# A change to a kernel

A Trainium2 kernel in raw Bass. Each change is traced through the code before it is run; then its result is given, and at the end why.

## The inputs

From the reference program:

~~~python
kernel_name = 'mk_gnn_preln_d2_gnn_r32_4d8591'
~~~

The reference program's inputs, by name, type and shape:

~~~text
x: float32 [50000, 128]
src: int32 [50000]
dst: int32 [50000]
edge_type_130: int32 [50000]
edge_weight: float32 [50000]
L0_gnn_W_in: float32 [128, 128]
L0_gnn_b_in: float32 [128]
L0_gnn_W1: float32 [128, 128]
L0_gnn_att1_src: float32 [4, 32]
L0_gnn_att1_dst: float32 [4, 32]
L0_gnn_bias1: float32 [128]
L0_gnn_W2: float32 [128, 128]
L0_gnn_att2_src: float32 [4, 32]
L0_gnn_att2_dst: float32 [4, 32]
L0_gnn_bias2: float32 [128]
L0_gnn_g1: float32 [128]
L0_gnn_be1: float32 [128]
L0_gnn_g2: float32 [128]
L0_gnn_be2: float32 [128]
L0_gnn_Wo1: float32 [128, 128]
L0_gnn_bo1: float32 [128]
L0_gnn_Wo2: float32 [128, 128]
L0_gnn_bo2: float32 [128]
L0_gnn_w_hop: float32 [128]
L0_gnn_W_out: float32 [128, 128]
L0_gnn_b_out: float32 [128]
L1_gnn_rel_emb: float32 [130, 128]
L1_gnn_neigh_w: float32 [128, 128]
L1_gnn_gamma: float32 [128]
L1_gnn_beta: float32 [128]
~~~

## The kernel

This version passes the check below. Parts that the changes do not touch are left out, as marked.

~~~python
from contextlib import ExitStack
import numpy as np
import concourse.bass as bass
from concourse import mybir
F32 = mybir.dt.float32
I32 = mybir.dt.int32
ALU = mybir.AluOpType
ACT = mybir.ActivationFunctionType
AX = mybir.AxisListType
N = 50000
C = 128
H = 4
D = C // H
A = 4
POOL_SETUP = 14
SL = 3
# ... lines 17 to 22 stand in the diff
GW = C + 2 * H
PW = C + 2 * H
HW = C + 1
CW = 3 * HW + 1
# ... lines 27 to 30 left out
ODE_STEPS = 4
DT = 1.0 / ODE_STEPS
class Steps:
    def __init__(self, eng, sem, i=None, per_iteration=0, base=0):
        self.eng, self.sem, self.i, self.per, self.base, self.n = eng, sem, i, per_iteration, base, 0
# ... lines 36 to 41 left out
    def wait(self):
        self.eng.wait_ge(self.sem, self.value())
# ... lines 44 to 46 left out
class Phase:
# ... lines 48 to 59 left out
    def sems(self, name, n=SL):
        return [self.sem(f"{name}{s}") for s in range(n)]
    def sb(self, name, shape, dt=F32):
        return self.stack.enter_context(self.nc.sbuf_tensor(f"{self.tag}_{name}", shape, dt))
    def sbs(self, name, shape, dt=F32, n=SL):
        return [self.sb(f"{name}{s}", shape, dt) for s in range(n)]
    def ps(self, name):
        return self.stack.enter_context(self.nc.psum_tensor(f"{self.tag}_{name}", [128, 512], F32))
    def pss(self, name, n=SL):
        return [self.ps(f"{name}{s}") for s in range(n)]
    def block(self):
        self.stack.callback(self.clear)
        return self.stack.enter_context(self.nc.Block())
class Pace:
    def __init__(self, eng, sem):
# ... lines 75 to 83 stand in the diff
def row(v):
    return v.rearrange("(a n) -> a n", a=1)
VECTORS = ("b_in", "g1", "be1", "g2", "be2", "bo1", "bo2", "gamma", "beta", "w_hop")
WEIGHTS = ("W_in", "Wo1", "Wo2", "W_out", "W1", "W2")
def setup(nc, t, d, r):
    with Phase(nc, "su") as ph:
# ... lines 90 to 93 left out
        zeroed = ph.sem("zeroed")
# ... lines 95 to 110 left out
        stored = ph.sem("stored")
        dsti = ph.sb("dsti", [128, EC], I32)
        dstf = ph.sb("dstf", [128, EC + 1])
        nd = ph.sb("nd", [128, 1], I32)
        isl = ph.sb("isl", [128, EC])
        ones_e = ph.sb("ones_e", [128, EC])
        real = ph.sb("real", [128, EC])
        sidf = ph.sb("sidf", [128, EC])
        sidx = ph.sb("sidx", [128, EC], I32)
# ... lines 120 to 125 stand in the diff
        half = ph.sb("half", [128, 4])
        asd = [ph.sb(f"asd{l}", [128, 2 * H]) for l in range(2)]
        raw = ph.sb("raw", [128, 6, 128])
# ... lines 129 to 150 left out
                                  d[k][h:h + 1, :].rearrange("a n -> n a")))
        @block.sync
        def _(sp):
# ... lines 154 to 160 stand in the diff
            for name, lo, w in (("pg", 0, PW), ("pc", PW, CW), ("p1", PW, HW + 1), ("p2", PW, HW + 1), ("pl", PW + CW, LW)):
                sp.dma_start(t[name][NULL:NULL + 1, :], nrow[:, lo:lo + w]).then_inc(stored, 16)
# ... lines 163 to 175 stand in the diff
            st.link(nc.gpsimd.memset(nrow[:, :], 0.0))
            nc.gpsimd.memset(nrow[:, C + H:PW], -BIG).then_inc(zeroed, 1)
            nc.gpsimd.memset(nrow[:, PW + CW + C:PW + CW + C + 1], 1.0).then_inc(zeroed, 1)
            st.link(nc.gpsimd.memset(r["ident"][:, :], 0.0))
            st.link(nc.gpsimd.affine_select(out=r["ident"][:, :], in_=r["ident"][:, :], compare_op=ALU.not_equal,
# ... lines 181 to 185 left out
            st.done(nc.gpsimd.iota(eidx[:, :], pattern=[[1, EC]], base=0, channel_multiplier=EC))
# ... lines 187 to 199 left out
        def _(pe):
            ident = r["ident"]
# ... lines 202 to 226 left out
            nc.tensor.matmul(pa[:, 0:128], wbt[:, :], r["Wa"][:, :], start=True, stop=True)
            nc.tensor.matmul(pa[:, 128:129], r["Wa"][:, :], r["bo2"][:, :], start=True, stop=True).then_inc(m_done, 1)
        @block.vector
        def _(dve):
# ... lines 231 to 253 left out
            v_.tensor_copy(dfb[:, 1, :], dstf[:, EC - 1:EC].broadcast_to([128, 128])).then_inc(ends_ready, 1)
# ... lines 255 to 270 left out
            v_.memset(u[:, :], float(1.0 / np.sqrt(np.float32(C)))).then_inc(uv_ready, 1)
# ... lines 272 to 285 left out
            for o, src, m in ((r["W_in"], raw[:, 0, :], 0), (r["Wa"], raw[:, 1, :], 1), (r["Wb"], raw[:, 2, :], 2),
                              (wbt, wt[:, 2, :], 2), (r["W_out"], raw[:, 3, :], 3)):
                v_.tensor_scalar(o[:, :], src, rn[:, m:m + 1], None, ALU.mult).then_inc(scaled, 1)
            dve.wait_ge(m_done, 1)
            st.link(v_.tensor_copy(r["WbWa"][:, :], pa[:, 0:128]))
            st.link(v_.tensor_copy(vec[:, :], pa[:, 128:129]))
            for k in range(2 * ODE_STEPS + 1):
                st.link(v_.scalar_tensor_tensor(r["tanh_bias"][:, k:k + 1], vec[:, :], k * DT / 2, r["bo1"][:, :],
# ... lines 294 to 313 stand in the diff
def over(v, n):
    return v.unsqueeze(3).broadcast_to(list(v.shape) + [n])
class Norms:
# ... lines 317 to 321 left out
    def measure(self, nc, st, pace, rows, s):
        for a in range(A):
            last = nc.vector.bn_stats(self.stats[:, s * A + a, :], rows[:, a, :])
# ... lines 325 to 330 left out
        v_ = nc.vector
# ... lines 332 to 355 left out
def node_in(nc, t, d, r):
    with Phase(nc, "ni") as ph:
# ... lines 358 to 368 left out
        stored = ph.sems("stored")
# ... lines 370 to 380 left out
        pt = ph.pss("pt")
# ... lines 382 to 385 left out
        def _(sp):
            def load_x(i, s):
                sp.dma_start(x[s][:, :, :].rearrange("p a c -> p (a c)"), node_rows(d["x"], i, s)).then_inc(x_in[s], 16)
            def load_idx(i, s):
                sp.dma_start(sidx[s][:, :], edge_columns(t["sidx"], i, s)).then_inc(idx_in[s], 16)
                sp.dma_start(eidx[s][:, :], edge_columns(t["eidx"], i, s)).then_inc(idx_in[s], 16)
            def store(i, s):
                sp.dma_start(node_rows(t["g"], i, s), g[s][:, :, :].rearrange("p a c -> p (a c)")).then_inc(stored[s], 16)
                sp.dma_start(node_rows(t["ed"], i, s), ed[s][:, :, :].rearrange("p a c -> p (a c)")).then_inc(stored[s], 16)
            def body(i):
                seen, used = value(sp, i + 1), value(sp, i * 64 + 64)
                if not isinstance(i, int):
                    before, was = sp.snap(i), sp.snap(i - 1)
                    for s in range(SL):
                        sp.wait_ge(g_ready[s], before)
# ... lines 401 to 422 left out
            def body(i):
                for s in range(SL):
                    pool.wait_ge(idx_in[s], i * 32 + 32)
                    pace.tick()
                    for a in range(A):
                        nc.gpsimd.indirect_dma_start(out=t["last_edge"], out_offset=at(sidx[s][:, a:a + 1]),
                                                     in_=eidx[s][:, a:a + 1], in_offset=None).then_inc(scattered[s], 16)
# ... lines 430 to 452 left out
        def _(pe):
            def body(i):
# ... lines 455 to 459 left out
                        last = nc.tensor.transpose(pt[s][:, a * 128:(a + 1) * 128], xn[s][:, a, :], r["ident"][:, :])
                    last.then_inc(turned[s], 1)
                for s in range(SL):
                    pe.wait_ge(relu_done[s], i + 1)
                    nc.tensor.matmul(pt[s][:, :], r["W_in"][:, :], xt[s][:, :], start=True, stop=True).then_inc(h_done[s], 1)
# ... lines 465 to 471 left out
        def _(act):
            def body(i):
                for s in range(SL):
                    act.wait_ge(turned[s], i + 1)
                    nc.scalar.activation(xt[s][:, :], pt[s][:, :], ACT.Relu).then_inc(relu_done[s], 1)
                for s in range(SL):
                    act.wait_ge(h_done[s], i + 1)
                    nc.scalar.activation(ht[s][:, :], pt[s][:, :], ACT.Gelu_apprx_tanh,
                                         bias=r["b_in"][:, 0:1]).then_inc(gelu_done[s], 1)
# ... lines 481 to 514 left out
def gat_edges(nc, t, d, r, tag, g_name, ed_name):
    with Phase(nc, tag) as ph:
# ... lines 517 to 523 left out
        stored = ph.sems("stored")
        srci = ph.sbs("srci", [128, A], I32)
        dsti = ph.sbs("dsti", [128, A], I32)
        rows = ph.sbs("rows", [128, A, GW])
# ... lines 528 to 530 left out
        arg = ph.sbs("arg", [128, 2, A, H])
# ... lines 532 to 538 left out
        def _(sp):
# ... lines 540 to 542 left out
            def store(i, s):
                sp.dma_start(edge_rows(t["pg"], i, s), out[s][:, :, :]).then_inc(stored[s], 16)
# ... lines 545 to 575 left out
            def body(i):
                for s in range(SL):
                    act.wait_ge(arg_ready[s], i + 1)
                    nc.scalar.activation(wts[s][:, :, :, :], arg[s][:, :, :, :], ACT.Exp).then_inc(exp_done[s], 1)
            rounds(act, body)
        @block.vector
        def _(dve):
            v_ = nc.vector
            before = out[SL - 1]
# ... lines 585 to 587 left out
            def body(i):
                st = Steps(dve, step, i, K)
                for s in range(SL):
# ... lines 591 to 616 left out
                    for a in range(A):
                        was = prev[:, 0:C] if a == 0 else o[:, a - 1, 0:C]
# ... lines 619 to 631 left out
def softmax_fix(nc, t, d, r, tag, name, heads, width):
    per = C // heads
    sums, tops = C, C + heads
    with Phase(nc, tag) as ph:
# ... lines 636 to 648 left out
        arg = ph.sb("arg", [128, heads, 128])
# ... lines 650 to 673 left out
                    last = nc.tensor.matmul(p[:, h * 128:(h + 1) * 128], mb[:, h, :], r["ident"][:, :], start=True, stop=True)
# ... lines 675 to 728 left out
    v_ = nc.vector
# ... lines 730 to 736 left out
    v_ = nc.vector
# ... lines 738 to 751 left out
def gat_nodes(nc, t, d, r, layer):
    own_rows, gain, shift = (("g", "g1", "be1"), ("g2", "g2", "be2"))[layer - 1]
    project_next = layer == 1
    with Phase(nc, f"gn{layer}") as ph:
# ... lines 756 to 768 left out
        stored = ph.sems("stored")
# ... lines 770 to 775 left out
        arg = ph.sbs("arg", [128, 2, A, H])
# ... lines 777 to 782 left out
        pt = ph.pss("pt")
# ... lines 784 to 789 left out
        def _(sp):
            def load_idx(i, s):
                sp.dma_start(idx[s][:, :], node_rows(t["last_edge"][0:NP, :], i, s)).then_inc(idx_in[s], 16)
            def load_own(i, s):
                sp.dma_start(own[s][:, :, :].rearrange("p a c -> p (a c)"), node_rows(t[own_rows], i, s)).then_inc(own_in[s], 16)
            def store(i, s):
                if project_next:
                    sp.dma_start(node_rows(t["g2"], i, s), g[s][:, :, :].rearrange("p a c -> p (a c)")).then_inc(stored[s], 16)
                    sp.dma_start(node_rows(t["ed2"], i, s), ed[s][:, :, :].rearrange("p a c -> p (a c)")).then_inc(stored[s], 16)
                else:
                    sp.dma_start(turned_rows(t["y0"], i, s), ht[s][:, :]).then_inc(stored[s], 16)
            result = g_ready if project_next else ht_ready
            def body(i):
# ... lines 803 to 806 left out
                if not isinstance(i, int):
                    before, was = sp.snap(i), sp.snap(i - 1)
                    for s in range(SL):
                        sp.wait_ge(result[s], before)
# ... lines 811 to 829 left out
            def body(i):
                for s in range(SL):
                    pool.wait_ge(idx_in[s], i * 16 + 16)
                    if not isinstance(i, int):
                        pool.wait_ge(mixed[s], i)
                    pace.tick()
                    gather_rows(nc, near[s], t["pg"][0:EP + 1, :], idx[s], near_in[s])
# ... lines 837 to 876 left out
                        last = nc.tensor.transpose(pt[s][:, a * 128:(a + 1) * 128], y[s][:, a, :], r["ident"][:, :])
# ... lines 878 to 887 left out
        def _(act):
            def body(i):
                for s in range(SL):
                    act.wait_ge(arg_ready[s], i + 1)
                    nc.scalar.activation(f[s][:, :, :, :], arg[s][:, :, :, :], ACT.Exp).then_inc(exp_done[s], 1)
# ... lines 893 to 895 left out
                for s in range(SL):
                    act.wait_ge(turned[s], i + 1)
                    if not isinstance(i, int) and not project_next:
                        act.wait_ge(stored[s], i * 16)
                    nc.scalar.activation(ht[s][:, :], pt[s][:, :], ACT.Identity, bias=r[shift][:, 0:1],
                                         scale=r[gain][:, 0:1]).then_inc(ht_ready[s], 1)
# ... lines 902 to 989 stand in the diff
            def look_up(i, e):
                s, a = e // A, e % A
                if a == 0:
                    pool.wait_ge(srci_in[s], i * 16 + 16)
                    if not isinstance(i, int):
                        pool.wait_ge(look_out[s], i * 16)
# ... lines 996 to 1126 stand in the diff
    stores = 1 if k == 3 else 2
    with Phase(nc, f"h{k}") as ph:
        idx_in = ph.sems("idx_in")
        rows_in = ph.sems("rows_in")
# ... lines 1131 to 1133 left out
        stored = ph.sems("stored")
        pool_pace = ph.sem("pool_pace")
        idx = ph.sbs("idx", [128, A], I32)
        rows = ph.sbs("rows", [128, A, width])
# ... lines 1138 to 1143 left out
        def _(sp):
            def load(i, s):
                sp.dma_start(idx[s][:, :], edge_columns(index, i, s)).then_inc(idx_in[s], 16)
            def store(i, s):
                lo = (k - 1) * HW
                if k < 3:
                    sp.dma_start(edge_rows(t[f"p{k}"], i, s), out[s][:, :, :]).then_inc(stored[s], 16)
                    sp.dma_start(edge_rows(t["pc"], i, s, lo, lo + HW), out[s][:, :, 0:HW]).then_inc(stored[s], 16)
                else:
                    sp.dma_start(edge_rows(t["pc"], i, s, lo, CW), out[s][:, :, :]).then_inc(stored[s], 16)
# ... lines 1154 to 1169 left out
            def body(i):
                for s in range(SL):
                    if not isinstance(i, int):
                        pool.wait_ge(row_ready[s], i)
                    pool.wait_ge(idx_in[s], i * 16 + 16)
                    pace.tick()
                    gather_rows(nc, rows[s], source, idx[s], rows_in[s])
            rounds(pool, body)
        @block.vector
        def _(dve):
# ... lines 1180 to 1182 left out
            def body(i):
                st = Steps(dve, step, i, K)
                for s in range(SL):
# ... lines 1186 to 1198 left out
                    for a in range(A):
                        was = prev[:, 0:HW] if a == 0 else o[:, a - 1, 0:HW]
# ... lines 1201 to 1209 left out
def hop_fix(nc, t, d, r, k):
    name, width = (("p1", HW + 1), ("p2", HW + 1), ("pc", CW))[k - 1]
    with Phase(nc, f"hf{k}") as ph:
# ... lines 1213 to 1221 left out
        def _(pe):
            nc.tensor.matmul(pc[:, 0:HW + 1], r["carry"][:, :], r["tail"][:, 0:HW + 1], start=True, stop=True).then_inc(summed, 1)
# ... lines 1224 to 1242 left out
def hop_nodes(nc, t, d, r):
    with Phase(nc, "hn") as ph:
# ... lines 1245 to 1270 left out
        arg = ph.sbs("arg", [128, A, 4])
# ... lines 1272 to 1278 left out
        pt = ph.pss("pt")
# ... lines 1280 to 1284 left out
        def _(sp):
# ... lines 1286 to 1295 left out
            def body(i, more=True):
                gathered, used = value(sp, i * 64 + 64), value(sp, i + 1)
                before, was = (0, 0) if isinstance(i, int) and i == 0 else (value(sp, i), value(sp, i - 1))
# ... lines 1299 to 1332 left out
            def body(i):
                for s in range(SL):
                    pool.wait_ge(idx_in[s], i * 16 + 16)
                    if not isinstance(i, int):
                        pool.wait_ge(weighted[s], i)
                    pace.tick()
                    gather_rows(nc, near[s], t["pc"][0:EP + 1, :], idx[s], near_in[s])
# ... lines 1340 to 1406 left out
                            last = nc.tensor.matmul(pt[s][:, a * 128:(a + 1) * 128], part[s][:, a, k, :], r["ident"][:, :],
                                                    start=(k == 0), stop=(k == 3))
# ... lines 1409 to 1442 left out
def relation_edges(nc, t, d, r):
    with Phase(nc, "re") as ph:
# ... lines 1445 to 1454 left out
        stored = ph.sems("stored")
        pool_pace = ph.sem("pool_pace")
        srci = ph.sbs("srci", [128, A], I32)
# ... lines 1458 to 1466 left out
        arg = ph.sbs("arg", [128, 2, A])
# ... lines 1468 to 1473 left out
        def _(sp):
# ... lines 1475 to 1482 left out
            def store(i, s):
                sp.dma_start(edge_rows(t["pl"], i, s), out[s][:, :, :]).then_inc(stored[s], 16)
# ... lines 1485 to 1500 left out
            def body(i):
                for s in range(SL):
                    if not isinstance(i, int):
                        pool.wait_ge(row_ready[s], i)
                    pool.wait_ge(idx_in[s], i * 32 + 32)
                    pace.tick()
                    gather_rows(nc, hs[s], t["h2"], srci[s], rows_in[s])
                    gather_rows(nc, hd[s], t["h2"], dsti[s], rows_in[s])
# ... lines 1509 to 1511 left out
            def body(i):
                for s in range(SL):
                    pe.wait_ge(hot_ready[s], i * 2 + 2)
                    for a in range(A):
                        o, c = pr[s][:, a * 128:(a + 1) * 128], slice(a * 128, (a + 1) * 128)
                        nc.tensor.matmul(o, hot_a[s][:, c], r["rel_a"][:, :], start=True, stop=False)
                        last = nc.tensor.matmul(o, hot_b[s][:, c], r["rel_b"][:, :], start=False, stop=True)
                    last.then_inc(rel_done[s], 1)
# ... lines 1520 to 1522 left out
            def body(i):
                for s in range(SL):
                    act.wait_ge(arg_ready[s], i + 1)
                    nc.scalar.activation(wts[s][:, :, :], arg[s][:, :, :], ACT.Exp).then_inc(exp_done[s], 1)
            rounds(act, body)
        @block.vector
        def _(dve):
# ... lines 1530 to 1533 left out
            def body(i):
# ... lines 1535 to 1540 left out
                for s in range(SL):
# ... lines 1542 to 1560 left out
                    for a in range(A):
                        was = prev[:, 0:C] if a == 0 else o[:, a - 1, 0:C]
# ... lines 1563 to 1571 left out
def norm_nodes(nc, t, d, r):
    with Phase(nc, "nn") as ph:
# ... lines 1574 to 1581 left out
        h_ready = ph.sems("h_ready")
        stored = ph.sems("stored")
# ... lines 1584 to 1587 left out
        end = ph.sem("end")
# ... lines 1589 to 1598 left out
        pt = ph.pss("pt")
# ... lines 1600 to 1603 left out
        def _(sp):
            def load(i, s):
                sp.dma_start(idx[s][:, :], node_rows(t["last_edge"][0:NP, :], i, s)).then_inc(idx_in[s], 16)
            def store(i, s):
                g = i * SL + s
                o = t["ht"][g] if isinstance(g, int) else t["ht"][bass.ds(g, 1)].rearrange("o p f -> (o p) f")
                sp.dma_start(o, ht[s][:, :]).then_inc(stored[s], 16)
# ... lines 1611 to 1628 left out
            def body(i):
                for s in range(SL):
                    pool.wait_ge(idx_in[s], i * 16 + 16)
                    if not isinstance(i, int):
                        pool.wait_ge(turned[s], i)
                    pace.tick()
                    gather_rows(nc, near[s], t["pl"][0:EP + 1, :], idx[s], near_in[s])
# ... lines 1636 to 1639 left out
        def _(dve):
            pace = Pace(dve, dve_pace)
            v_ = nc.vector
            def body(i):
# ... lines 1644 to 1649 left out
                for s in range(SL):
                    dve.wait_ge(h_ready[s], i + 1)
# ... lines 1652 to 1670 left out
        def _(pe):
            def body(i):
# ... lines 1673 to 1677 left out
                        last = nc.tensor.transpose(pt[s][:, a * 128:(a + 1) * 128], near[s][:, a, 0:C], r["ident"][:, :])
                    last.then_inc(turned[s], 1)
                for s in range(SL):
                    pe.wait_ge(nt_ready[s], i + 1)
                    if not isinstance(i, int):
                        pe.wait_ge(h_ready[s], i)
# ... lines 1684 to 1686 left out
        def _(act):
            def body(i):
                for s in range(SL):
                    act.wait_ge(turned[s], i + 1)
                    nc.scalar.activation(nt[s][:, :], pt[s][:, :], ACT.Copy).then_inc(nt_ready[s], 1)
                for s in range(SL):
                    act.wait_ge(h_done[s], i + 1)
                    if not isinstance(i, int):
                        act.wait_ge(stored[s], i * 16)
                        act.wait_ge(stats_done[s], i)
                    nc.scalar.activation(ht[s][:, :], po[s][:, :], ACT.Copy).then_inc(h_ready[s], 1)
            rounds(act, body)
def out_nodes(nc, t, d, r, out):
    with Phase(nc, "on") as ph:
# ... lines 1701 to 1705 left out
        stored = ph.sems("stored")
# ... lines 1707 to 1710 left out
        pt = ph.pss("pt")
        block = ph.block()
        @block.sync
        def _(sp):
# ... lines 1715 to 1718 left out
            def load_x(i, s):
                sp.dma_start(x1[s][:, :], node_rows(t["x1"], i, s)).then_inc(x_in[s], 16)
# ... lines 1721 to 1731 left out
        def _(act):
            def body(i):
# ... lines 1734 to 1739 left out
                for s in range(SL):
                    act.wait_ge(o_ready[s], i + 1)
                    act.dma_start(node_rows(out, i, s), o[s][:, :]).then_inc(stored[s], 16)
# ... lines 1743 to 1747 left out
            def body(i):
                for s in range(SL):
                    pe.wait_ge(tanh_done[s], i + 1)
                    if not isinstance(i, int):
                        pe.wait_ge(o_ready[s], i)
                    for a in range(A):
                        last = nc.tensor.transpose(pt[s][:, a * 128:(a + 1) * 128], th[s][:, a * 128:(a + 1) * 128], r["ident"][:, :])
                    last.then_inc(turned[s], 1)
            rounds(pe, body)
        @block.vector
        def _(dve):
            def body(i):
                for s in range(SL):
                    dve.wait_ge(turned[s], i + 1)
                    dve.wait_ge(x_in[s], i * 16 + 16)
                    if not isinstance(i, int):
                        dve.wait_ge(stored[s], i * 16)
                    nc.vector.tensor_tensor(o[s][:, :], pt[s][:, :], x1[s][:, :], ALU.add).then_inc(o_ready[s], 1)
            rounds(dve, body)
def build(nc, d, out, upto=99):
    t = {}
    def dram(name, shape, dt=F32):
        t[name] = nc.dram_tensor(f"w_{name}", shape, dt, kind="Internal").ap()
    dram("g", (NP, GW))
    dram("ed", (NP, H))
    dram("g2", (NP, GW))
    dram("ed2", (NP, H))
    dram("pg", (EP + 129, PW))
    dram("p1", (EP + 129, HW + 1))
# ... lines 1777 to 1789 stand in the diff
        r = {}
        def keep(name, shape, dt=F32):
            r[name] = stack.enter_context(nc.sbuf_tensor(f"r_{name}", shape, dt))
        for k in ("ident", "W_in", "Wa", "Wb", "WbWa", "W_out", "neigh_w", "rel_a", "carry", "carry_mask"):
# ... lines 1794 to 1796 left out
        for k in ("pid", "low", "spare", "dfirst", "fix_get", "fix_put"):
            keep(k, [128, 1], I32)
# ... lines 1799 to 1850 left out
NAMES = {"L0_gnn_W_in": "W_in", "L0_gnn_b_in": "b_in", "L0_gnn_W1": "W1", "L0_gnn_att1_src": "att1_src",
# ... lines 1852 to 1854 left out
         "L0_gnn_bo2": "bo2", "L0_gnn_w_hop": "w_hop", "L0_gnn_W_out": "W_out", "L0_gnn_b_out": "b_out",
         "L1_gnn_rel_emb": "rel_emb", "L1_gnn_neigh_w": "neigh_w", "L1_gnn_gamma": "gamma", "L1_gnn_beta": "beta"}
def lay_out(inputs):
# ... lines 1858 to 1865 stand in the diff
    return arrays
def kernel(**inputs):
    import concourse.bacc as _bacc
# ... lines 1869 to 1873 left out
    out = nc.dram_tensor("out_0", (NP, C), F32, kind="ExternalOutput").ap()
# ... lines 1875 to 1877 left out
~~~

## The check

Each version is built for the chip and then run in the instruction-level simulator with its race detector on. The run must end, and the outputs must be finite and agree with the reference within bounds. A version can fail by a data race, a semaphore race, a deadlock, NaN or inf, wrong values, a read of memory that it has not written, or a refusal by the build. The simulator fills memory that was never written with NaN and refuses most reads of bytes that still belong to an earlier tile.

## Change 1, to the kernel above

~~~diff
--- before.py
+++ after.py
@@ -17,6 +17,8 @@
 G = 512
 IT = 33
 NP = IT * SL * G
+OSL = 4
+OIT = 25
 EC = IT * SL * A
 EP = 128 * EC
 NULL = EP
@@ -75,9 +77,9 @@
         self.eng, self.sem = eng, sem
     def tick(self):
         self.eng.sem_inc(self.sem, 1)
-def rounds(eng, body):
+def rounds(eng, body, turns=IT):
     body(0)
-    with eng.Fori(1, IT) as i:
+    with eng.Fori(1, turns) as i:
         body(i)
 def col(v):
     return v.rearrange("(p a) -> p a", a=1)
@@ -120,6 +122,7 @@
         eidx = ph.sb("eidx", [128, EC], I32)
         nulli = ph.sb("nulli", [128, EC], I32)
         nrow = ph.sb("nrow", [1, PW + CW + LW])
+        zeros = ph.sb("zeros", [128, G])
         ut = ph.sb("ut", [128, 128])
         lt = ph.sb("lt", [128, 128])
         ones = ph.sb("ones", [128, 128])
@@ -154,7 +157,7 @@
             sp.dma_start(dsti[:, :], d["dst"]).then_inc(dst_in, 16)
             sp.wait_ge(nd_set, 1)
             sp.dma_start(nd[0:127, :], d["dst"][1:128, 0:1]).then_inc(next_in, 16)
-            sp.wait_ge(zeroed, 7)
+            sp.wait_ge(zeroed, 8)
             for o, i_ in loads:
                 sp.dma_start(o, i_).then_inc(loaded, 16)
             sp.dma_start(t["last_edge"][0:NP, :].rearrange("(p e) a -> p (e a)", p=128), nulli[:, :]).then_inc(stored, 16)
@@ -163,13 +166,15 @@
             sp.wait_ge(flags_ready, 1)
             sp.dma_start(t["sidx"], sidx[:, :]).then_inc(stored, 16)
             sp.dma_start(t["eidx"], eidx[:, :]).then_inc(stored, 16)
-            sp.wait_ge(stored, 16 * 8)
+            sp.dma_start(t["y0"][IT * SL], zeros[:, :]).then_inc(stored, 16)
+            sp.wait_ge(stored, 16 * 9)
         @block.gpsimd
         def _(pool):
             st = Steps(pool, pool_step)
             nc.gpsimd.memset(nd[:, :], -1).then_inc(nd_set, 1)
             nc.gpsimd.memset(asd[0][:, :], 0.0).then_inc(zeroed, 1)
             nc.gpsimd.memset(asd[1][:, :], 0.0).then_inc(zeroed, 1)
+            nc.gpsimd.memset(zeros[:, :], 0.0).then_inc(zeroed, 1)
             nc.gpsimd.memset(r["bias1_all"][:, :], 0.0).then_inc(zeroed, 1)
             nc.gpsimd.memset(r["bias2_all"][:, :], 0.0).then_inc(zeroed, 1)
             nc.gpsimd.memset(nulli[:, :], NULL).then_inc(zeroed, 1)
@@ -294,20 +299,20 @@
                                                 ALU.mult, ALU.add))
 def value(eng, v):
     return v if isinstance(v, int) else eng.snap(v)
-def node_rows(ap, i, s):
+def node_rows(ap, i, s, slots=SL):
     v = ap.rearrange("(g p a) c -> g p (a c)", p=128, a=A)
-    g = i * SL + s
+    g = i * slots + s
     return v[g] if isinstance(g, int) else v[bass.ds(g, 1)].rearrange("o p f -> (o p) f")
-def edge_columns(ap, i, s):
-    j = (i * SL + s) * A
+def edge_columns(ap, i, s, slots=SL):
+    j = (i * slots + s) * A
     return ap[:, j:j + A] if isinstance(j, int) else ap[:, bass.ds(j, A)]
 def edge_rows(ap, i, s, lo=0, hi=None):
     v = ap[0:EP, :].rearrange("(p j) c -> p j c", p=128)
     hi = ap.shape[1] if hi is None else hi
     j = (i * SL + s) * A
     return v[:, j:j + A, lo:hi] if isinstance(j, int) else v[:, bass.ds(j, A), lo:hi]
-def turned_rows(ap, i, s):
-    g = i * SL + s
+def turned_rows(ap, i, s, slots=SL):
+    g = i * slots + s
     return ap[g] if isinstance(g, int) else ap[bass.ds(g, 1)].rearrange("o p f -> (o p) f")
 def at(ap):
     return bass.IndirectOffsetOnAxis(ap=ap, axis=0)
@@ -902,88 +907,102 @@
             rounds(act, body)
 def ode_nodes(nc, t, d, r):
     with Phase(nc, "od") as ph:
-        y0_in = ph.sems("y0_in")
-        srci_in = ph.sems("srci_in")
-        look_in = ph.sems("look_in")
-        look_out = ph.sems("look_out")
-        y0b_ready = ph.sems("y0b_ready")
-        mm_done = ph.sems("mm_done")
-        z0_ready = ph.sems("z0_ready")
-        t_ready = ph.sems("t_ready")
-        z_ready = ph.sems("z_ready")
-        tt_ready = ph.sems("tt_ready")
-        ut_ready = ph.sems("ut_ready")
-        v_ready = ph.sems("v_ready")
-        u_ready = ph.sems("u_ready")
-        y_ready = ph.sems("y_ready")
-        back = ph.sems("back")
-        h_part = ph.sems("h_part")
-        h_ready = ph.sems("h_ready")
-        stored = ph.sems("stored")
+        y0_in = ph.sems("y0_in", OSL)
+        srci_in = ph.sems("srci_in", OSL)
+        look_in = ph.sems("look_in", OSL)
+        look_out = ph.sems("look_out", OSL)
+        y0b_ready = ph.sems("y0b_ready", OSL)
+        mm_done = ph.sems("mm_done", OSL)
+        z0_ready = ph.sems("z0_ready", OSL)
+        t_ready = ph.sems("t_ready", OSL)
+        z_ready = ph.sems("z_ready", OSL)
+        tt_ready = ph.sems("tt_ready", OSL)
+        ut_ready = ph.sems("ut_ready", OSL)
+        v_ready = ph.sems("v_ready", OSL)
+        u_ready = ph.sems("u_ready", OSL)
+        y_ready = ph.sems("y_ready", OSL)
+        back = ph.sems("back", OSL)
+        h_part = ph.sems("h_part", OSL)
+        h_ready = ph.sems("h_ready", OSL)
+        stored = ph.sems("stored", OSL)
         pool_pace = ph.sem("pool_pace")
-        srci = ph.sbs("srci", [128, A], I32)
-        look = ph.sbs("look", [128, A], I32)
-        y0 = ph.sbs("y0", [128, G])
-        y0b = ph.sbs("y0b", [128, G])
-        z0 = ph.sbs("z0", [128, G])
-        zs = ph.sbs("zs", [128, G])
-        z = ph.sbs("z", [128, G])
-        tk = [ph.sbs(f"t{k + 1}_", [128, G]) for k in range(4)]
-        tt = ph.sbs("tt", [128, G])
-        ut = ph.sbs("ut", [128, G])
-        v = ph.sbs("v", [128, G])
-        u = ph.sbs("u", [128, G])
-        yt = ph.sbs("yt", [128, G])
-        h = ph.sbs("h", [128, A, HW])
-        pz = ph.pss("pz")
-        pt = ph.pss("pt")
+        srci = ph.sbs("srci", [128, A], I32, OSL)
+        look = ph.sbs("look", [128, A], I32, OSL)
+        y0 = ph.sbs("y0", [128, G], n=OSL)
+        y0b = ph.sbs("y0b", [128, G], n=OSL)
+        z0 = ph.sbs("z0", [128, G], n=OSL)
+        zs = ph.sbs("zs", [128, G], n=OSL)
+        z = ph.sbs("z", [128, G], n=OSL)
+        tk = [ph.sbs(f"t{k + 1}_", [128, G], n=OSL) for k in range(4)]
+        tt = ph.sbs("tt", [128, G], n=OSL)
+        ut = ph.sbs("ut", [128, G], n=OSL)
+        v = ph.sbs("v", [128, G], n=OSL)
+        u = ph.sbs("u", [128, G], n=OSL)
+        yt = ph.sbs("yt", [128, G], n=OSL)
+        h = ph.sbs("h", [128, A, HW], n=OSL)
+        pz = ph.pss("pz", OSL)
+        pt = ph.pss("pt", 2)
         pw = ph.pss("pw", 2)
         block = ph.block()
         MM = 4 * ODE_STEPS + 1
         TT = 4 * ODE_STEPS
         ZZ = 4 * ODE_STEPS - 1
-        BEATS = MM + SL - 1
+        def place(i, beat, s):
+            if beat >= s:
+                return None if isinstance(i, int) and i == OIT else (i, beat - s)
+            return None if isinstance(i, int) and i == 0 else (i - 1, beat - s + MM)
+        def beats(eng, stage):
+            def body(i):
+                for beat in range(MM):
+                    for s in range(OSL):
+                        stage(i, beat, s)
+            rounds(eng, body, OIT)
+            for beat in range(OSL - 1):
+                for s in range(OSL):
+                    stage(OIT, beat, s)
         @block.sync
         def _(sp):
             def load_y0(i, s):
-                sp.dma_start(y0[s][:, :], turned_rows(t["y0"], i, s)).then_inc(y0_in[s], 16)
+                sp.dma_start(y0[s][:, :], turned_rows(t["y0"], i, s, OSL)).then_inc(y0_in[s], 16)
             def load_srci(i, s):
-                sp.dma_start(srci[s][:, :], edge_columns(d["src"], i, s)).then_inc(srci_in[s], 16)
+                sp.dma_start(srci[s][:, :], edge_columns(d["src"], i, s, OSL)).then_inc(srci_in[s], 16)
             def store_look(i, s):
-                sp.dma_start(edge_columns(t["src_edge"], i, s), look[s][:, :]).then_inc(look_out[s], 16)
+                sp.dma_start(edge_columns(t["src_edge"], i, s, OSL), look[s][:, :]).then_inc(look_out[s], 16)
             def store(i, s):
-                sp.dma_start(node_rows(t["h"], i, s), h[s][:, :, :].rearrange("p a c -> p (a c)")).then_inc(stored[s], 16)
+                sp.dma_start(node_rows(t["h"], i, s, OSL), h[s][:, :, :].rearrange("p a c -> p (a c)")).then_inc(stored[s], 16)
             def body(i):
                 turn, product, looked = value(sp, i + 1), value(sp, i * MM + 1), value(sp, i * 64 + 64)
-                for s in range(SL):
+                for s in range(OSL):
                     sp.wait_ge(y0b_ready[s], turn)
                     sp.wait_ge(mm_done[s], product)
                     load_y0(i + 1, s)
                 if not isinstance(i, int):
                     before, was = sp.snap(i), sp.snap(i - 1)
-                    for s in range(SL):
+                    for s in range(OSL):
                         sp.wait_ge(h_ready[s], before)
                         store(was, s)
-                for s in range(SL):
+                for s in range(OSL):
                     sp.wait_ge(look_in[s], looked)
                     store_look(i, s)
                     load_srci(i + 1, s)
-            for s in range(SL):
+            for s in range(OSL):
                 load_y0(0, s)
                 load_srci(0, s)
             body(0)
-            with sp.Fori(1, IT - 1) as i:
+            with sp.Fori(1, OIT - 1) as i:
                 body(i)
-            for s in range(SL):
-                sp.wait_ge(look_in[s], IT * 64)
-                store_look(IT - 1, s)
-            for i in (IT - 2, IT - 1):
-                for s in range(SL):
-                    sp.wait_ge(h_ready[s], i + 1)
-                    store(i, s)
-            for s in range(SL):
-                sp.wait_ge(look_out[s], IT * 16)
-                sp.wait_ge(stored[s], IT * 16)
+            for s in range(OSL):
+                sp.wait_ge(h_ready[s], OIT - 1)
+                store(OIT - 2, s)
+            for s in range(OSL):
+                sp.wait_ge(look_in[s], OIT * 64)
+                store_look(OIT - 1, s)
+            for s in range(OSL):
+                sp.wait_ge(h_ready[s], OIT)
+                store(OIT - 1, s)
+            for s in range(OSL):
+                sp.wait_ge(look_out[s], OIT * 16)
+                sp.wait_ge(stored[s], OIT * 16)
         @block.gpsimd
         def _(pool):
             pace = Pace(pool, pool_pace)
@@ -996,131 +1015,130 @@
                     pace.tick()
                 nc.gpsimd.indirect_dma_start(out=look[s][:, a:a + 1], out_offset=None, in_=t["last_edge"][0:NP, :],
                                              in_offset=at(srci[s][:, a:a + 1])).then_inc(look_in[s], 16)
-            def body(i):
-                for beat in range(BEATS):
-                    for s in range(SL):
-                        n, k = divmod(beat - s, 4)
-                        if k == 0 and 0 < n < ODE_STEPS:
-                            pool.wait_ge(u_ready[s], i * ODE_STEPS + n)
-                            pool.wait_ge(t_ready[s], i * TT + 4 * n + 1)
-                            nc.gpsimd.tensor_tensor(out=ut[s][:, :], in0=u[s][:, :], in1=tk[0][s][:, :],
-                                                    op=ALU.add).then_inc(ut_ready[s], 1)
-                        if k == 2 and 0 <= n < ODE_STEPS:
-                            pool.wait_ge(t_ready[s], i * TT + 4 * n + 3)
-                            nc.gpsimd.tensor_tensor(out=tt[s][:, :], in0=tk[1][s][:, :], in1=tk[2][s][:, :],
-                                                    op=ALU.add).then_inc(tt_ready[s], 1)
-                    if 1 <= beat <= SL * A:
-                        look_up(i, beat - 1)
-            rounds(pool, body)
+            def stage(i, beat, s):
+                if place(i, beat, s):
+                    turn, q = place(i, beat, s)
+                    n, k = divmod(q, 4)
+                    if k == 0 and 0 < n < ODE_STEPS:
+                        pool.wait_ge(u_ready[s], turn * ODE_STEPS + n)
+                        pool.wait_ge(t_ready[s], turn * TT + q + 1)
+                        nc.gpsimd.tensor_tensor(out=ut[s][:, :], in0=u[s][:, :], in1=tk[0][s][:, :],
+                                                op=ALU.add).then_inc(ut_ready[s], 1)
+                    if k == 2:
+                        pool.wait_ge(t_ready[s], turn * TT + q + 1)
+                        nc.gpsimd.tensor_tensor(out=tt[s][:, :], in0=tk[1][s][:, :], in1=tk[2][s][:, :],
+                                                op=ALU.add).then_inc(tt_ready[s], 1)
+                if s == OSL - 1 and 1 <= beat <= OSL * A and not (isinstance(i, int) and i == OIT):
+                    look_up(i, beat - 1)
+            beats(pool, stage)
         @block.vector
         def _(dve):
             v_ = nc.vector
-            def body(i):
-                def arg(s, n, k):
-                    q = 4 * n + k
-                    dve.wait_ge(mm_done[s], i * MM + q + 1)
-                    if q == 1:
-                        dve.wait_ge(z0_ready[s], i + 1)
-                    first = z0[s] if k == 0 or n == 0 else zs[s]
-                    v_.scalar_tensor_tensor((zs if k == 0 else z)[s][:, :], pz[s][:, :], (DT / 6, DT / 2, DT / 2, DT)[k],
-                                            first[:, :], ALU.mult, ALU.add).then_inc(z_ready[s], 1)
-                def middle(s, n):
-                    dve.wait_ge(tt_ready[s], i * ODE_STEPS + n + 1)
-                    if n > 0:
-                        dve.wait_ge(ut_ready[s], i * (ODE_STEPS - 1) + n)
-                    before = tk[0][s] if n == 0 else ut[s]
-                    v_.scalar_tensor_tensor(v[s][:, :], tt[s][:, :], 2.0, before[:, :], ALU.mult, ALU.add).then_inc(v_ready[s], 1)
-                def total(s, n):
-                    dve.wait_ge(t_ready[s], i * TT + 4 * n + 4)
-                    dve.wait_ge(v_ready[s], i * ODE_STEPS + n + 1)
-                    v_.tensor_tensor(u[s][:, :], v[s][:, :], tk[3][s][:, :], ALU.add).then_inc(u_ready[s], 1)
-                def end(s):
-                    dve.wait_ge(mm_done[s], i * MM + MM)
-                    v_.scalar_tensor_tensor(yt[s][:, :], pz[s][:, :], DT / 6, y0b[s][:, :],
-                                            ALU.mult, ALU.add).then_inc(y_ready[s], 1)
-                for beat in range(BEATS):
-                    for s in range(SL):
-                        n, k = divmod(beat - s, 4)
-                        if 0 < beat - s < TT:
-                            arg(s, n, k)
-                            if k == 3:
-                                middle(s, n)
-                        if beat - s == TT:
-                            end(s)
-                        p, was = (s - 1, beat - s + 1) if s > 0 else (SL - 1, beat - SL)
-                        if 0 <= was < TT and was % 4 == 3:
-                            total(p, was // 4)
-            rounds(dve, body)
+            def arg(turn, s, q):
+                n, k = divmod(q, 4)
+                dve.wait_ge(mm_done[s], turn * MM + q + 1)
+                if q == 1:
+                    dve.wait_ge(z0_ready[s], turn + 1)
+                first = z0[s] if k == 0 or n == 0 else zs[s]
+                v_.scalar_tensor_tensor((zs if k == 0 else z)[s][:, :], pz[s][:, :], (DT / 6, DT / 2, DT / 2, DT)[k],
+                                        first[:, :], ALU.mult, ALU.add).then_inc(z_ready[s], 1)
+            def middle(turn, s, n):
+                dve.wait_ge(tt_ready[s], turn * ODE_STEPS + n + 1)
+                if n > 0:
+                    dve.wait_ge(ut_ready[s], turn * (ODE_STEPS - 1) + n)
+                before = tk[0][s] if n == 0 else ut[s]
+                v_.scalar_tensor_tensor(v[s][:, :], tt[s][:, :], 2.0, before[:, :], ALU.mult, ALU.add).then_inc(v_ready[s], 1)
+            def total(turn, s, n):
+                dve.wait_ge(t_ready[s], turn * TT + 4 * n + 4)
+                dve.wait_ge(v_ready[s], turn * ODE_STEPS + n + 1)
+                v_.tensor_tensor(u[s][:, :], v[s][:, :], tk[3][s][:, :], ALU.add).then_inc(u_ready[s], 1)
+            def end(turn, s):
+                dve.wait_ge(mm_done[s], turn * MM + MM)
+                v_.scalar_tensor_tensor(yt[s][:, :], pz[s][:, :], DT / 6, y0b[s][:, :],
+                                        ALU.mult, ALU.add).then_inc(y_ready[s], 1)
+            def stage(i, beat, s):
+                now = place(i, beat, s)
+                if now and 0 < now[1] < TT:
+                    arg(now[0], s, now[1])
+                    if now[1] % 4 == 3:
+                        middle(now[0], s, now[1] // 4)
+                elif now and now[1] == TT:
+                    end(now[0], s)
+                p = (s - 1) % OSL
+                then = place(i, beat if s > 0 else beat - 1, p)
+                if then and then[1] % 4 == 3:
+                    total(then[0], p, then[1] // 4)
+            beats(dve, stage)
         @block.tensor
         def _(pe):
             def turn_back(s, turns):
                 pe.wait_ge(y_ready[s], turns)
-                for a in range(A):
-                    nc.tensor.transpose(pt[s][:, a * 128:(a + 1) * 128], yt[s][:, a * 128:(a + 1) * 128], r["ident"][:, :])
                 if s > 1:
                     pe.wait_ge(h_ready[s - 2], turns)
+                for a in range(A):
+                    nc.tensor.transpose(pt[s % 2][:, a * 128:(a + 1) * 128], yt[s][:, a * 128:(a + 1) * 128], r["ident"][:, :])
                 for a in range(A):
                     last = nc.tensor.matmul(pw[s % 2][:, a:a + 1], yt[s][:, a * 128:(a + 1) * 128], r["w_hop"][:, :],
                                             start=True, stop=True)
                 last.then_inc(back[s], 1)
-            def body(i):
-                def product(s, w, src):
-                    nc.tensor.matmul(pz[s][:, :], r[w][:, :], src[s][:, :], start=True, stop=True).then_inc(mm_done[s], 1)
-                for beat in range(BEATS):
-                    for s in range(SL):
-                        q = beat - s
-                        n, k = divmod(q, 4)
-                        if q == 0:
-                            pe.wait_ge(y0_in[s], i * 16 + 16)
-                            if not isinstance(i, int):
-                                pe.wait_ge(y_ready[s], i)
-                            product(s, "Wa", y0)
-                            if not isinstance(i, int):
-                                turn_back(s, i)
-                        elif q == 1:
-                            pe.wait_ge(t_ready[s], i * TT + 1)
-                            pe.wait_ge(z0_ready[s], i + 1)
-                            product(s, "WbWa", tk[0])
-                        elif 0 < q < MM:
-                            if k == 0:
-                                pe.wait_ge(u_ready[s], i * ODE_STEPS + n)
-                            else:
-                                pe.wait_ge(t_ready[s], i * TT + q)
-                            pe.wait_ge(z_ready[s], i * ZZ + q - 1)
-                            product(s, "WbWa" if q < TT else "Wb", u if k == 0 else tk[k - 1])
-            rounds(pe, body)
-            for s in range(SL):
-                turn_back(s, IT)
+            def product(s, w, src):
+                nc.tensor.matmul(pz[s][:, :], r[w][:, :], src[s][:, :], start=True, stop=True).then_inc(mm_done[s], 1)
+            def stage(i, beat, s):
+                if not place(i, beat, s):
+                    return
+                turn, q = place(i, beat, s)
+                if q == 0:
+                    pe.wait_ge(y0_in[s], i * 16 + 16)
+                    if not isinstance(i, int):
+                        pe.wait_ge(y_ready[s], i)
+                    product(s, "Wa", y0)
+                    if not isinstance(i, int):
+                        turn_back(s, i)
+                elif q == 1:
+                    pe.wait_ge(t_ready[s], turn * TT + 1)
+                    pe.wait_ge(z0_ready[s], turn + 1)
+                    product(s, "WbWa", tk[0])
+                else:
+                    n, k = divmod(q, 4)
+                    if k == 0:
+                        pe.wait_ge(u_ready[s], turn * ODE_STEPS + n)
+                    else:
+                        pe.wait_ge(t_ready[s], turn * TT + q)
+                    pe.wait_ge(z_ready[s], turn * ZZ + q - 1)
+                    product(s, "WbWa" if q < TT else "Wb", u if k == 0 else tk[k - 1])
+            beats(pe, stage)
+            for s in range(OSL):
+                turn_back(s, OIT)
         @block.scalar
         def _(act):
             def rows(s, turns):
                 act.wait_ge(back[s], turns)
-                nc.scalar.activation(h[s][:, :, 0:C], pt[s][:, :].rearrange("p (a c) -> p a c", a=A),
+                nc.scalar.activation(h[s][:, :, 0:C], pt[s % 2][:, :].rearrange("p (a c) -> p a c", a=A),
                                      ACT.Copy).then_inc(h_part[s], 1)
                 act.wait_ge(h_part[s], turns)
                 nc.scalar.activation(h[s][:, :, C], pw[s % 2][:, 0:A], ACT.Copy).then_inc(h_ready[s], 1)
-            def body(i):
-                for beat in range(TT + SL - 1):
-                    for s in range(SL):
-                        q = beat - s
-                        n, k = divmod(q, 4)
-                        if q == 0:
-                            act.wait_ge(mm_done[s], i * MM + 1)
-                            nc.scalar.activation(tk[0][s][:, :], pz[s][:, :], ACT.Tanh, bias=r["tanh_bias"][:, 0:1]).then_inc(t_ready[s], 1)
-                            nc.scalar.activation(z0[s][:, :], pz[s][:, :], ACT.Copy).then_inc(z0_ready[s], 1)
-                            nc.scalar.activation(y0b[s][:, :], y0[s][:, :], ACT.Identity, bias=r["bo2"][:, 0:1]).then_inc(y0b_ready[s], 1)
-                            if not isinstance(i, int):
-                                rows(s, i)
-                        elif 0 < q < TT:
-                            if q == TT - 1 and not isinstance(i, int):
-                                act.wait_ge(stored[s], i * 16)
-                            act.wait_ge(z_ready[s], i * ZZ + q)
-                            b = 2 * n + (0, 1, 1, 2)[k]
-                            nc.scalar.activation(tk[k][s][:, :], (zs if k == 0 else z)[s][:, :], ACT.Tanh,
-                                                 bias=r["tanh_bias"][:, b:b + 1]).then_inc(t_ready[s], 1)
-            rounds(act, body)
-            for s in range(SL):
-                rows(s, IT)
+            def stage(i, beat, s):
+                if not place(i, beat, s):
+                    return
+                turn, q = place(i, beat, s)
+                if q == 0:
+                    act.wait_ge(mm_done[s], i * MM + 1)
+                    nc.scalar.activation(tk[0][s][:, :], pz[s][:, :], ACT.Tanh, bias=r["tanh_bias"][:, 0:1]).then_inc(t_ready[s], 1)
+                    nc.scalar.activation(z0[s][:, :], pz[s][:, :], ACT.Copy).then_inc(z0_ready[s], 1)
+                    nc.scalar.activation(y0b[s][:, :], y0[s][:, :], ACT.Identity, bias=r["bo2"][:, 0:1]).then_inc(y0b_ready[s], 1)
+                    if not isinstance(i, int):
+                        rows(s, i)
+                elif q < TT:
+                    if q == TT // 2 and not isinstance(i, int):
+                        act.wait_ge(stored[s], i * 16)
+                    act.wait_ge(z_ready[s], turn * ZZ + q)
+                    n, k = divmod(q, 4)
+                    b = 2 * n + (0, 1, 1, 2)[k]
+                    nc.scalar.activation(tk[k][s][:, :], (zs if k == 0 else z)[s][:, :], ACT.Tanh,
+                                         bias=r["tanh_bias"][:, b:b + 1]).then_inc(t_ready[s], 1)
+            beats(act, stage)
+            for s in range(OSL):
+                rows(s, OIT)
 def hop_edges(nc, t, d, r, k):
     source, index, width = ((t["h"], d["src"], HW), (t["p1"][0:EP + 1, :], t["src_edge"], HW + 1),
                             (t["p2"][0:EP + 1, :], t["src_edge"], HW + 1))[k - 1]
@@ -1777,13 +1795,13 @@
     dram("p2", (EP + 129, HW + 1))
     dram("pc", (EP + 129, CW))
     dram("pl", (EP + 129, LW))
-    dram("h", (NP, HW))
+    dram("h", (OIT * OSL * G, HW))
     dram("x1", (NP, C))
     dram("h2", (NP, C))
     dram("ht", (IT * SL, 128, G))
-    dram("y0", (IT * SL, 128, G))
+    dram("y0", (OIT * OSL, 128, G))
     dram("last_edge", (NP + EP, 1), I32)
-    dram("src_edge", (128, EC), I32)
+    dram("src_edge", (128, OIT * OSL * A), I32)
     dram("sidx", (128, EC), I32)
     dram("eidx", (128, EC), I32)
     with ExitStack() as stack, nc.allow_non_contiguous_dma(reason="one word for each partition"):
@@ -1858,8 +1876,9 @@
     def edges(name, fill):
         return np.concatenate([np.asarray(inputs[name]), np.full(EP - N, fill, np.int32)]).reshape(128, EC)
     x = np.asarray(inputs["x"])
+    more = np.full((128, OIT * OSL * A - EC), N, np.int32)
     arrays = {"x": np.concatenate([x, np.zeros((NP - N, C), x.dtype)]),
-              "src": edges("src", N), "dst": edges("dst", N)}
+              "src": np.concatenate([edges("src", N), more], axis=1), "dst": edges("dst", N)}
     arrays["rel_t"] = np.ascontiguousarray(edges("edge_type_130", 0).T)
     for name, short in NAMES.items():
         arrays[short] = np.ascontiguousarray(inputs[name])
~~~

### Trace

1. The diff, hunk by hunk.
 - Constants OSL=4 and OIT=25 are added.
 - `rounds` takes a trip count.
 - `setup` gets `zeros` [128,512], one more `zeroed` increment and one more `stored` DMA, into `t["y0"][99]`.
 - `node_rows`, `edge_columns` and `turned_rows` take `slots`, with SL as default.
 - `ode_nodes` goes from 3 to 4 slots, from 33 to 25 turns and to a rotating schedule through `place` and `beats`. `pz` has 4 banks, `pt` goes from 3 to 2, `pw` stays at 2.
 - In that phase the SP tail is reordered, the `stored` wait moves from q=15 to q=8, and the `h_ready` wait moves before the transposes.
 - DRAM `h`, `y0`, `src_edge` and the input `src` grow.

2. Setup counts. Increments of `zeroed` are asd0, asd1, zeros, bias1_all, bias2_all, nulli and two on nrow, which is 8, matching `sp.wait_ge(zeroed, 8)`. DMAs on `stored` are last_edge 1, null rows 5, sidx, eidx and y0, which is 9, matching `16 * 9`. Any other waiter on `zeroed` is in left-out lines. The zeros DMA follows the wait of 8, so its source is written.

3. Shapes. NP = 33·3·512 = 50688, which is 99 groups, and the new phase covers 25·4 = 100. Group 99 of y0 comes from setup and groups 0 to 98 from `gat_nodes` with default slots. The last `edge_columns` start is (24·4+3)·4 = 396, ending at 400, equal to OIT·OSL·A. The extra `src` columns hold N=50000, below NP, so `last_edge` is indexed in range. `h` has 51200 rows, exactly 100 groups. Phases using SL read columns below 396. These close.

4. Space. PSUM takes 4+2+2 = 8 banks of 2 KiB. SBUF has 14 arrays of 2048 B plus `h` 2064 B and two small index tiles per slot, near 30.8 KB; four slots take about 123 KB, far from 208 KiB with the few resident matrices shown. This phase needs 18·4+1 = 73 semaphores.

5. Does `place` cover every (turn, q) exactly once? At i=0, slot 3 runs beats 3..16, q=0..13. Body 1, beats 0..2, gives turn 0, q=14,15,16. Body 24 gives turn 24, q=0..13 for slot 3, and the tail with i=25, beats 0..2, gives q=14..16, while `beat >= s` returns None. Slot 0 finishes q=16 at beat 16. Every slot has 17 products per turn.

6. Totals use the previous slot. For s=0 it is p=3 at `beat - 1`. Beat 0 of body i gives (i-1, 13), which is what slot 3 did at beat 16 before. At i=0 it returns None. Slot 3's q=15 is totalled at beat 2, s=0 of the next body or tail, before `end` at beat 2, s=3. That gives q=3,7,11,15, so four `u_ready` per turn, matching `turn * ODE_STEPS + n`. q=16 has remainder 0 and adds none.

7. Other counts per turn: `t_ready` 16, `z_ready` 15 (=ZZ), `tt_ready` 4 at q=2,6,10,14, `ut_ready` 3, `mm_done` 17. PE at q=16 of turn i-1 waits `u_ready` 4(i-1)+4 and `z_ready` 15(i-1)+15. All match.

8. Does a new turn overwrite live data? PE at q=0 waits `y_ready[s] >= i`, so `end` has read `pz` and `y0b`. ACT overwrites t1, z0 and y0b only after `mm_done` i·17+1, downstream of that. Pool's last ut and tt reads feed `middle`, `total`, u and the product at q=16, all before that `end`. SP reloads y0 after both `y0b_ready` and the first product. `yt` is rewritten only after product 17, issued after `turn_back`; the Trainium skill on TensorE says matmuls complete in program order.

9. Is sharing `pt[s % 2]` ordered? Slots 2 and 3 wait `h_ready[s-2] >= turns` before the transposes, and `h_ready` follows both ACT reads. Slot 0 in turn i reuses the bank of slot 2, filled with turns i-1. The chain is `h_ready[2]` i-1, SP's `wait_ge(h_ready[s], before)`, the store, `stored[2]`, ACT's wait at q=8 of body i-1, then a tanh whose `t_ready[2]` PE takes at q=9, before body i. For the final call, slot 0 is covered by `stored[2] >= 384` in body 24. Slots 1 and 3 run alike. The `pw` banks follow the same chain, so neither a bank collision nor an overwrite remains.

10. Does the early `stored` wait deadlock? In body i ACT reaches it for slot 0 at beat 8. SP's store(i-1) needs `y0b_ready` i+1 and `h_ready` i for all slots, produced by ACT at beats 0..3. SP also had to finish body(i-1), whose `look_in` 64i comes from Pool beats 1..16 of body i-1. In the final turn, SP's loop ends at i=23 with store(22), then the tail issues store(23) before waiting for `look_in` 1600. ACT in body 24 needs 24·16 = 384, which is stores 0..23. Closed by the new tail order.

11. PE against ACT at beat 2: PE's `turn_back(2, i)` waits `h_ready[0] >= i`, done by ACT at beat 0 from `back[0]`, given by PE at beat 0. ACT's beat 0 needs only `z_ready` of turn i-1 at q=15 and q=14, from products already issued. No cycle. The final loops run 0,1,2,3 on both sides and also pass.

12. Look-ups: e=0..15 at beats 1..16, s=3, four for each slot, so `look_in` rises 64 per turn. `look_up` waits `srci_in` i·16+16 and `look_out` i·16, supplied by SP body(i-1). Its tail at i=OIT is excluded. One store per slot is in flight on `look_out` and on `stored`, since Pool and ACT wait for the former one first. A semaphore shared by two DMAs in flight, against which the Trainium skill on DMA warns, does not arise.

13. The h write: `rows(s, i+1)` in body i+1 follows `stored >= i*16` at q=8 of body i. `rows(s, 25)` follows 384. Ordered.

14. Waits on `(i-1)*…` expressions are affine like those already present. At i=1 they give turn 0.

15. Forecast: nothing found fails. The riskiest access is slot 0's transpose into `pt[0]` after slot 2's previous use, closed by `act.wait_ge(stored[s], i * 16)` at q=8. What remains is the left-out setup lines and how the builder handles more register expressions. A pass is expected.

Verdict before the run: it passes the check (chance of passing: 85 in 100).

### Result

The version passed the check.

## Why change 1 passed

A near version deadlocked:

~~~text
DeadlockException: Deadlock detected!
simulate(): machine quiescent with 14 timeline(s) still parked — deadlock:
  The program has branches, so an instruction said to be still to come may never run.
  Core 0: PE is stuck at I-5976 (EventSemaphore, just before kernel.py:1085): od_u_ready3 (Sem151) is 99 and must be >= 100. Everything found on this core that adds to it has run; DVE I-5384 (TensorTensor, kernel.py:1054) is the last in program order.
  Core 0: PL is stuck at I-6393 (
~~~

From that version to this one:

~~~diff
--- before.py
+++ after.py
@@ -950,5 +950,5 @@
         def place(i, beat, s):
             if beat >= s:
-                return i, beat - s
+                return None if isinstance(i, int) and i == OIT else (i, beat - s)
             return None if isinstance(i, int) and i == 0 else (i - 1, beat - s + MM)
         def beats(eng, stage):
@@ -959,5 +959,5 @@
             rounds(eng, body, OIT)
             for beat in range(OSL - 1):
-                for s in range(beat + 1, OSL):
+                for s in range(OSL):
                     stage(OIT, beat, s)
         @block.sync
~~~

The fragile place is the end of the skewed schedule. `stage` on DVE totals the previous slot: for `s == 0` it takes `p = 3` at `beat - 1`. Slot 3's q=15 of turn 24 falls at tail beat 1, since 1-3+17 = 15, so its `total` is made only by `stage(OIT, 2, 0)`. The line that keeps it is `for s in range(OSL):` in the tail.

The near version used `range(beat + 1, OSL)`, which never visits s=0. Slot 3 then gets 24·4+3 = 99 totals. PE at q=16 of turn 24 waits for `turn * ODE_STEPS + n` = 24·4+4 = 100. The message shows exactly this: `od_u_ready3` is 99 and must be >= 100, with DVE I-5384, a TensorTensor as in `total`, the last that adds to it. Slots 0 to 2 get their last total in body 24 or at tail beat 0, s=3.

Visiting every s also reaches pairs with `beat >= s`, which would start turn 25. `return None if isinstance(i, int) and i == OIT` stops them; the full range without that guard was not run. The deciding rule is in the code, a wait needs as many increments as it names, and the message confirms it.

On a chip. No chip run of this version is shown, and a pass in the simulator leaves that open.

The trace in hindsight. The forecast was right. Step 6 decided it: slot 3's q=15 is totalled at "beat 2, s=0 of the next body or tail", giving four `u_ready` per turn.

Step 11, "needs only z_ready": false. ACT's beat 0 first waits for `mm_done[0]` at 17i+1, then `back[0]` and `h_part[0]`. No cycle follows, as PE issues that product and `turn_back` first.

Step 12, "A semaphore shared by two DMAs in flight ... does not arise": false. Four gathers per slot share `look_in[s]`. It is harmless because only the full 64i+64 is waited for.

Steps 2 and 14 rested partly on left-out lines or the builder; the pass settles those doubts for the check.

To carry over. When a loop is rotated so that one slot's work is issued from another slot's stage, run the epilogue by hand for every engine and check that each semaphore reaches its last awaited value, including stages visited only for a neighbour's work.
